# FFN hidden-weight exactness check reduced to an int8 wholeness test on raw blocks, with expert gates recomputed on a later schedule

A Trainium2 kernel in raw Bass, reviewed for correctness before it was run.

## The reference

~~~python
import numpy as np
import jax
import jax.numpy as jnp
def _softmax(x, axis=-1):
    return jax.nn.softmax(x, axis=axis)
def _gelu(x):
    return jax.nn.gelu(x, approximate=True)
def _silu(x):
    return jax.nn.silu(x)
def _sigmoid(x):
    return jax.nn.sigmoid(x)
def _layernorm(x, axis=-1, eps=1e-05):
    m = jnp.mean(x, axis=axis, keepdims=True)
    v = jnp.var(x, axis=axis, keepdims=True)
    return (x - m) / jnp.sqrt(v + eps)
def _scatter_add(tgt, idx, src, axis=0):
    return tgt.at[idx].add(src)
def _segment_sum(src, seg, n):
    return jax.ops.segment_sum(src, seg, n)
kernel_name = 'mk_decoder_postln_d1_seqx_r4_37e981'
def setup_inputs(seed: int=0):
    np.random.seed(seed)
    _w = jnp.asarray
    def _rec_inputs():
        import jax
        import jax.numpy as jnp
        _rk = jax.random.key(seed)
        x = -0.0005207 + 1.001 * jax.random.normal(jax.random.fold_in(_rk, 1), (16, 128, 256), jnp.float32)
        _lenS = 128 - jax.random.randint(jax.random.fold_in(_rk, 7), (16,), 0, max(1, 128 // 4) + 1, jnp.int32)
        _lenS2 = 128 - jax.random.randint(jax.random.fold_in(_rk, 8), (16,), 0, max(1, 128 // 4) + 1, jnp.int32)
        _ctx_512P = jax.random.normal(jax.random.fold_in(_rk, 11), (16, 16, 128), jnp.float32)
        _ctx_512c = jax.random.dirichlet(jax.random.fold_in(_rk, 511), 0.3 * jnp.ones((16,), jnp.float32), (16, 128))
        _ctx_512t = jnp.einsum('bsk,bkd->bsd', _ctx_512c, _ctx_512P)
        _ctx_512t = _ctx_512t * jax.lax.rsqrt(jnp.mean(jnp.square(_ctx_512t)) + 1e-12) * 0.953939
        ctx_512 = 0.502058 + 0.29099 * (_ctx_512t + 0.3 * jax.random.normal(jax.random.fold_in(_rk, 611), (16, 128, 128), jnp.float32))
        itok_BxS2xS_0_7 = jax.random.randint(jax.random.fold_in(_rk, 12), (16, 128, 128), 0, 8, jnp.int32)
        return (x, ctx_512, itok_BxS2xS_0_7)
    x, ctx_512, itok_BxS2xS_0_7 = _rec_inputs()
    def _L0_attn_setup():
        import jax, jax.numpy as jnp
        import numpy as np
        import math
        B, S, D, H, DH = (4, 512, 256, 8, 64)
        SCALE = 1.0 / math.sqrt(DH)
        EPS = 1e-08
        def _xavier(key, shape, gain):
            std = gain * np.sqrt(2.0 / (shape[0] + shape[1]))
            return (jax.random.normal(key, shape, jnp.float32) * std).astype(jnp.float32)
        def _stable_lse(a, b):
            m = jnp.maximum(a, b)
            return m + jnp.log1p(jnp.exp(-jnp.abs(a - b)))
        key = jax.random.key(seed)
        ks = jax.random.split(key, 7)
        return {'x': jax.random.normal(ks[0], (B, S, D), jnp.float32), 'W_q': _xavier(ks[1], (H * DH, D), 0.1), 'W_k': _xavier(ks[2], (H * DH, D), 0.1), 'W_v': _xavier(ks[3], (D, D), 1.0), 'W_alpha_w': jax.random.normal(ks[4], (H * DH, D), jnp.float32) * 0.01, 'W_alpha_b': jnp.ones((H * DH,), jnp.float32), 'W_o': _xavier(ks[5], (D, D), 0.1)}
    _L0_attn_all = _L0_attn_setup()
    _L0_attn_in = {k: v for k, v in _L0_attn_all.items() if k in ('W_q', 'W_k', 'W_v', 'W_alpha_w', 'W_alpha_b', 'W_o')}
    del _L0_attn_all
    def _L0_xattn_setup():
        import jax, jax.numpy as jnp
        import numpy as np
        key = jax.random.key(seed)
        k1, k2, k3, k4, k5 = jax.random.split(key, 5)
        B, K, S, E, I, D = (4, 2, 128, 8, 256, 512)
        x = jax.random.normal(k1, (B, S, I), dtype=jnp.float32)
        weights = jax.random.uniform(k2, (B, K, S), dtype=jnp.float32)
        ensembles = jax.random.randint(k3, (B, K, S), 0, E, dtype=jnp.int64)
        lim1 = float(np.sqrt(6.0 / (D + I)))
        proj_in = jax.random.uniform(k4, (E, D, I), dtype=jnp.float32, minval=-lim1, maxval=lim1)
        proj_out = jax.random.uniform(k5, (E, I, D), dtype=jnp.float32, minval=-lim1, maxval=lim1)
        return {'x': x, 'weights': weights, 'ensembles': ensembles, 'proj_in': proj_in, 'proj_out': proj_out}
    _L0_xattn_all = _L0_xattn_setup()
    _L0_xattn_in = {k: v for k, v in _L0_xattn_all.items() if k in ('proj_in', 'proj_out')}
    del _L0_xattn_all
    def _L0_ffn_setup():
        import jax, jax.numpy as jnp
        import numpy as np
        D_IN, D_HID = (256, 1024)
        def _ternary(key, shape):
            return jax.random.randint(key, shape, -1, 2).astype(jnp.float32)
        def _tlin(x, w, s):
            return jnp.einsum('bsi,oi->bso', x, w) * s
        key = jax.random.key(seed)
        ks = jax.random.split(key, 12)
        inv = lambda fan: 1.0 / np.sqrt(fan).astype(np.float32)
        return {'x': jax.random.normal(ks[0], (4, 512, D_IN), dtype=jnp.float32), 'w1_w': _ternary(ks[1], (D_HID, D_IN)), 'w1_s': jax.random.uniform(ks[2], (D_HID,), dtype=jnp.float32) * inv(D_IN), 'w2_w': _ternary(ks[3], (D_HID, D_IN)), 'w2_s': jax.random.uniform(ks[4], (D_HID,), dtype=jnp.float32) * inv(D_IN), 'h1_w': _ternary(ks[5], (D_HID, D_HID)), 'h1_s': jax.random.uniform(ks[6], (D_HID,), dtype=jnp.float32) * inv(D_HID), 'h2_w': _ternary(ks[7], (D_HID, D_HID)), 'h2_s': jax.random.uniform(ks[8], (D_HID,), dtype=jnp.float32) * inv(D_HID), 'w3_w': _ternary(ks[9], (D_IN, D_HID)), 'w3_s': jax.random.uniform(ks[10], (D_IN,), dtype=jnp.float32) * inv(D_HID)}
    _L0_ffn_all = _L0_ffn_setup()
    _L0_ffn_in = {k: v for k, v in _L0_ffn_all.items() if k in ('w1_w', 'w1_s', 'w2_w', 'w2_s', 'h1_w', 'h1_s', 'h2_w', 'h2_s', 'w3_w', 'w3_s')}
    del _L0_ffn_all
    return {'x': x, 'ctx_512': ctx_512, 'itok_BxS2xS_0_7': itok_BxS2xS_0_7, 'L0_attn_W_q': _L0_attn_in['W_q'], 'L0_attn_W_k': _L0_attn_in['W_k'], 'L0_attn_W_v': _L0_attn_in['W_v'], 'L0_attn_W_alpha_w': _L0_attn_in['W_alpha_w'], 'L0_attn_W_alpha_b': _L0_attn_in['W_alpha_b'], 'L0_attn_W_o': _L0_attn_in['W_o'], 'L0_xattn_proj_in': _L0_xattn_in['proj_in'], 'L0_xattn_proj_out': _L0_xattn_in['proj_out'], 'L0_ffn_w1_w': _L0_ffn_in['w1_w'], 'L0_ffn_w1_s': _L0_ffn_in['w1_s'], 'L0_ffn_w2_w': _L0_ffn_in['w2_w'], 'L0_ffn_w2_s': _L0_ffn_in['w2_s'], 'L0_ffn_h1_w': _L0_ffn_in['h1_w'], 'L0_ffn_h1_s': _L0_ffn_in['h1_s'], 'L0_ffn_h2_w': _L0_ffn_in['h2_w'], 'L0_ffn_h2_s': _L0_ffn_in['h2_s'], 'L0_ffn_w3_w': _L0_ffn_in['w3_w'], 'L0_ffn_w3_s': _L0_ffn_in['w3_s']}
def reference(x, ctx_512, itok_BxS2xS_0_7, L0_attn_W_q, L0_attn_W_k, L0_attn_W_v, L0_attn_W_alpha_w, L0_attn_W_alpha_b, L0_attn_W_o, L0_xattn_proj_in, L0_xattn_proj_out, L0_ffn_w1_w, L0_ffn_w1_s, L0_ffn_w2_w, L0_ffn_w2_s, L0_ffn_h1_w, L0_ffn_h1_s, L0_ffn_h2_w, L0_ffn_h2_s, L0_ffn_w3_w, L0_ffn_w3_s):
    import jax
    import jax.numpy as jnp
    def _L0_attn_ref(x, W_q, W_k, W_v, W_alpha_w, W_alpha_b, W_o):
        import jax, jax.numpy as jnp
        import numpy as np
        import math
        B, S, D, H, DH = (4, 512, 256, 8, 64)
        SCALE = 1.0 / math.sqrt(DH)
        EPS = 1e-08
        def _xavier(key, shape, gain):
            std = gain * np.sqrt(2.0 / (shape[0] + shape[1]))
            return (jax.random.normal(key, shape, jnp.float32) * std).astype(jnp.float32)
        def _stable_lse(a, b):
            m = jnp.maximum(a, b)
            return m + jnp.log1p(jnp.exp(-jnp.abs(a - b)))
        Bx, Sx, _ = x.shape
        q = (x @ W_q.T).reshape(Bx, Sx, H, DH)
        k = (x @ W_k.T).reshape(Bx, Sx, H, DH)
        v = x @ W_v.T
        b = (q * k).sum(-1) * SCALE
        alpha = (x @ W_alpha_w.T + W_alpha_b).reshape(Bx, Sx, H, DH)
        a = -jax.nn.softplus(alpha).sum(-1)
        vs = jnp.sign(v)
        vs = jnp.where(vs == 0, jnp.ones_like(vs), vs)
        vl = jnp.log(jnp.abs(v) + EPS)
        ln0 = b[:, 0]
        nm0 = b[:, 0, :, None] + vl[:, 0, None, :]
        sg0 = jnp.broadcast_to(vs[:, 0, None, :], nm0.shape)
        y0 = (sg0 * jnp.exp(nm0 - ln0[..., None])).sum(-2)
        def step(carry, inp):
            ln, nm, sg = carry
            a_t, b_t, vl_t, vs_t = inp
            ln = _stable_lse(a_t + ln, b_t)
            dec = a_t[..., None] + nm
            new = b_t[..., None] + vl_t[:, None, :]
            m = jnp.maximum(dec, new)
            ssum = sg * jnp.exp(dec - m) + vs_t[:, None, :] * jnp.exp(new - m)
            nsg = jnp.sign(ssum)
            nsg = jnp.where(nsg == 0, jnp.ones_like(nsg), nsg)
            nm = m + jnp.log(jnp.abs(ssum) + EPS)
            y = (nsg * jnp.exp(nm - ln[..., None])).sum(-2)
            return ((ln, nm, nsg), y)
        xs = (jnp.moveaxis(a[:, 1:], 1, 0), jnp.moveaxis(b[:, 1:], 1, 0), jnp.moveaxis(vl[:, 1:], 1, 0), jnp.moveaxis(vs[:, 1:], 1, 0))
        _, ys = jax.lax.scan(step, (ln0, nm0, sg0), xs)
        y = jnp.concatenate([y0[:, None, :], jnp.moveaxis(ys, 0, 1)], axis=1)
        return y @ W_o.T
    def _L0_xattn_ref(x, weights, ensembles, proj_in, proj_out):
        import jax, jax.numpy as jnp
        import numpy as np
        E = proj_in.shape[0]
        h = jax.nn.relu(jnp.einsum('edi,bsi->bsed', proj_in, x))
        o = jnp.einsum('eid,bsed->bsei', proj_out, h)
        onehot = jax.nn.one_hot(ensembles, E, dtype=x.dtype)
        gate = jnp.einsum('bks,bkse->bse', weights, onehot)
        return jnp.einsum('bsei,bse->bsi', o, gate)
    def _L0_ffn_ref(x, w1_w, w1_s, w2_w, w2_s, h1_w, h1_s, h2_w, h2_s, w3_w, w3_s):
        import jax, jax.numpy as jnp
        import numpy as np
        D_IN, D_HID = (256, 1024)
        def _ternary(key, shape):
            return jax.random.randint(key, shape, -1, 2).astype(jnp.float32)
        def _tlin(x, w, s):
            return jnp.einsum('bsi,oi->bso', x, w) * s
        h = jax.nn.silu(_tlin(x, w1_w, w1_s)) * _tlin(x, w2_w, w2_s)
        h = jax.nn.gelu(_tlin(h, h1_w, h1_s), approximate=False)
        h = jax.nn.gelu(_tlin(h, h2_w, h2_s), approximate=False)
        return _tlin(h, w3_w, w3_s)
    x = _layernorm(x + _L0_attn_ref(x, L0_attn_W_q, L0_attn_W_k, L0_attn_W_v, L0_attn_W_alpha_w, L0_attn_W_alpha_b, L0_attn_W_o), axis=-1)
    x = _layernorm(x + _L0_xattn_ref(x, ctx_512, itok_BxS2xS_0_7, L0_xattn_proj_in, L0_xattn_proj_out), axis=-1)
    x = _layernorm(x + _L0_ffn_ref(x, L0_ffn_w1_w, L0_ffn_w1_s, L0_ffn_w2_w, L0_ffn_w2_s, L0_ffn_h1_w, L0_ffn_h1_s, L0_ffn_h2_w, L0_ffn_h2_s, L0_ffn_w3_w, L0_ffn_w3_s), axis=-1)
    return x
_drawn_inputs = setup_inputs
def setup_inputs(seed=0):
    import zlib
    import numpy as np
    out = dict(_drawn_inputs(seed))
    spreads = {'L0_attn_W_alpha_b': (1.0, 0.2)}
    factors = {'L0_attn_W_q': 8.0,
     'L0_attn_W_k': 8.0,
     'L0_ffn_w1_w': 8.0,
     'L0_ffn_w1_s': 8.0,
     'L0_ffn_w2_w': 8.0,
     'L0_ffn_w2_s': 8.0,
     'L0_ffn_h1_w': 8.0,
     'L0_ffn_h1_s': 8.0,
     'L0_ffn_h2_w': 8.0,
     'L0_ffn_h2_s': 8.0,
     'L0_ffn_w3_w': 8.0,
     'L0_ffn_w3_s': 8.0}
    for name, (base, spread) in spreads.items():
        noise = np.random.default_rng([zlib.crc32(name.encode()), seed]).standard_normal(out[name].shape)
        drawn = base * np.exp(spread * noise) if base else spread * noise
        out[name] = jnp.asarray(drawn.astype(out[name].dtype))
    for name, factor in factors.items():
        out[name] = (out[name] * factor).astype(out[name].dtype)
    return out
~~~

## The kernel before

This version passed the check below.

Parts that the change does not touch are left out, as marked.

~~~python
import math
from contextlib import ExitStack
import numpy as np
import concourse.bass as bass
from concourse import mybir
F32 = mybir.dt.float32
F32R = mybir.dt.float32r
I32 = mybir.dt.int32
U16 = mybir.dt.uint16
ALU = mybir.AluOpType
ACT = mybir.ActivationFunctionType
AX_X = mybir.AxisListType.X
RMAX = bass.bass_isa.ReduceOp.max
P = 128
B, S, D = 16, 128, 256
H, DH = 8, 64
HD = H * DH
E, DX = 8, 512
F = 1024
DC, XC, FC = D // P, DX // P, F // P
J = 4
G = B // J
N = J * S
WP = 3 * HD + D
WX = DC * DX + XC * D
WF = 2 * DC * F + 2 * FC * F + FC * D
PIECE = 512
LN_EPS = 1e-5
EPS = 1e-8
SCALE = 1.0 / math.sqrt(DH)
LOWEST = -3.0e38
WARM = 8
VANISH = EPS * 2.0 ** -26
RAISED = 2.0 ** 40
HALF = F // 2
KH = HALF // P
PRODUCTS = 7
QUADS = 2 * KH
CHECKED = QUADS * PRODUCTS
W_PIECES = (2 * DC * F + FC * D) // PIECE
PAIRS = G // 2
TILES_A_PAIR = (2 * PRODUCTS + 4) * KH
assert S == P and B * H == P and HALF == PIECE and QUADS == 8 and W_PIECES == 2 * 6 and G == 2 * PAIRS
def decoder_kernel(nc, x, xT, wproj, wo, wv_rows, wo_rows, alpha_b, ctx, itok, wx, wffn, ffn_s, w3_s, out):
    with ExitStack() as stack:
        base = [16512]
        def region(nbytes):
            at = base[0]
            base[0] += nbytes
            return at
        def at(name, offset, shape, dt=F32):
            return nc.alloc_sbuf_tensor_at(name, [P, *shape], dt, offset=offset)
        def at_r(name, offset, shape):
            return at(name, offset, shape, F32R)
        def both(name, offset, shape):
            return at(name + "_r", offset, shape, F32R), at(name + "_f", offset, shape)
        def sem(name):
            return stack.enter_context(nc.semaphore(name))
        o_x, o_xh, o_xl = region(B * D * 4), region(B * D * 4), region(B * D * 4)
        o_w, o_ha, o_hb = region(WF * 4), region(2 * FC * N * 4), region(2 * FC * N * 4)
        x_tok = at("x_tok", o_x, [B, D])
        xT_hi = at_r("xT_hi", o_xh, [DC, B * S])
        xT_lo = at_r("xT_lo", o_xl, [DC, B * S])
        def small(name, shape, dt=F32):
            return at(name, region(-(-4 * math.prod(shape) // 32) * 32), shape, dt)
        gates, ident, scales = small("gates", [B, E]), small("ident", [P]), small("scales", [4, FC])
        expert_no = small("expert_no", [E])
# ... lines 68 to 75 left out
        o_stage = base[0]
        stage = small("stage", [2, PIECE])
        o_right = base[0]
        right = small("right", [2, D])
        assert base[0] <= 229344
        xs_hi = at_r("xs_hi", o_xh, [B, DC, S])
        xs_lo, x0T = both("xs_lo", o_xl, [B, DC, S])
        wp_hi = at_r("wp_hi", o_w, [DC, WP])
        wp_lo, wp_raw = both("wp_lo", o_w + 14336, [DC, WP])
        wo_hi = at_r("wo_hi", o_w + 28672, [DC, D])
        wo_lo, wo_raw = both("wo_lo", o_w + 30720, [DC, D])
        u_sb = at("u_sb", o_w, [B, D])
        vT_hi = at_r("vT_hi", o_w + 32768, [DC, B * S])
        vT_lo = at_r("vT_lo", o_w + 49152, [DC, B * S])
        ctx_sb = at("ctx_sb", o_w + 65536, [B, S])
        itok_sb = at("itok_sb", o_w + 73728, [B, S], I32)
        vp = at("vp", o_w + 81920, [2, N])
        masked_late = at("masked_late", o_w + 81920, [14, S])
        sgn = at("sgn", o_w + 86016, [N])
        bias_b = at("bias_b", o_w + 88064, [HD])
        q_sb, k_sb, qk, al, sp = (at(n, o_ha + 4096 * i, [2, HD]) for i, n in enumerate(["q_sb", "k_sb", "qk", "al", "sp"]))
        bT, aT, mT, decT, betT, eT, rT, BT, AT = (
# ... lines 98 to 101 left out
        v_size, v_sizes = at("v_size", o_ha + 29184, [N]), at("v_sizes", o_ha + 31232, [G * DC])
        v_rows = at("v_rows", o_w + 32768, [B, D])
        r_now, v_now, n_now, raw_now, mx_now, sg_now, w_row = (
            at(n, o_w + 49152 + 1024 * i, [D]) for i, n in enumerate(
                ["r_now", "v_now", "n_now", "raw_now", "mx_now", "sg_now", "w_row"]))
        r_heads = at("r_heads", o_w + 57344, [H, D])
        w_scratch = at("w_scratch", o_ha, [B, D])
        wx_both = at_r("wx_both", o_hb, [2, 2, WX])
        wx_hi, wx_lo = wx_both[:, 0], wx_both[:, 1]
        wx_raw = at("wx_raw", o_hb + 2 * WX * 4, [2, WX])
        hx_hi = at_r("hx_hi", o_ha, [2, XC, N])
        hx_lo = at_r("hx_lo", o_ha + 2 * XC * N * 4, [2, XC, N])
        raw_quads = at("raw_quads", o_w, [2, 4, PIECE])
        sums = at("sums", o_w + 16384, [2, 4, PIECE])
        rounded = at_r("rounded", o_w + 57344, [2, PIECE])
        neq = at("neq", o_w + 61440, [CHECKED + W_PIECES])
        wf_hi = at_r("wf_hi", o_w + 65536, [W_PIECES * PIECE])
        wring = [at_r(f"wring{n}", o_w + 32768 + 8192 * n, [KH, HALF]) for n in range(4)]
        hring = [at_r(f"hring{n}", o_w + 8192 * n, [KH, N]) for n in range(3)]
        y_s = at("y_s", o_w + 24576, [4, D])
        part_r, part = zip(*(both(f"part{n}", o_ha + 8192 * n, [KH, N]) for n in range(8)))
        xf_hi, xf_lo = at_r("xf_hi", o_xh, [DC, 2 * N]), at_r("xf_lo", o_xh + 8192, [DC, 2 * N])
        silu = at("silu", o_xl, [2, N])
        row_halves = at("row_halves", o_xl + 4096, [J, 2, D], U16)
        x_turned = at("x_turned", o_xl + 4096, [DC, N])
        turned_halves = at("turned_halves", o_stage, [J, 2, DC, S], U16)
        xn2 = at("xn2", o_xl + 10240, [J, D])
        s3_b = at("s3_b", o_xl + 14336, [D])
        wf_raw = at("wf_raw", o_w, [WF])
        xf_wide = at("xf_wide", o_xh, [DC, N])
        ha_wide, hb_wide = at("ha_wide", o_ha, [FC, N]), at("hb_wide", o_hb, [FC, N])
        y_wide = at("y_wide", o_right, [2, D])
        bank = [stack.enter_context(nc.psum_tensor(f"bank{i}", [P, 512], F32)) for i in range(8)]
        v_dram = nc.dram_tensor("v_dram", (B, S, D), F32, kind="Internal").ap()
        r_dram = nc.dram_tensor("r_dram", (P, S, D), F32, kind="Internal").ap()
        h_dram = nc.dram_tensor("h_dram", (2, PRODUCTS, P, KH, HALF), F32, kind="Internal").ap()
# ... lines 138 to 277 left out
        s_out_done = sem("out_done")
        block = stack.enter_context(nc.Block())
        def groups(eng, body, *more):
            with eng.Fori(0, G - 1) as g:
# ... lines 282 to 290 left out
                step(g, True)
            step(G - 1, False)
        def pairs_of_experts(eng, body):
            with eng.Fori(1, E // 2 - 1) as p:
                body(p, False)
            body(E // 2 - 1, True)
        IN, OUT = slice(0, DC * DX), slice(DC * DX, WX)
        W1, W2, W3 = 0, DC * F, 2 * DC * F
        H_AT = [2 * DC * F, 2 * DC * F + FC * F]
        W3_AT = 2 * DC * F + 2 * FC * F
        def quad(n):
            return divmod(n, KH)
        CHECKS = [("block", 0), ("block", 2), ("block", 3), ("sum", 0), ("sum", 1), ("sum", 2), ("sum", 3)]
        def checked(n, i):
            kind, at_ = CHECKS[i]
            return (raw_quads if kind == "block" else sums)[:, n % 2, at_]
        A1, B1 = bank[0:4], bank[4:8]
        PARTS = [dict(f11=0, f21=1, f12=2, f22=3, t1=4, t2=5, t4=6),
                 dict(f11=7, f21=4, f12=0, f22=1, t1=5, t2=2, t4=3),
                 dict(f11=6, f21=5, f12=7, f22=4)]
        MOVING = ["f11", "f21", "t2", "t1", "f12", "f22", "t4"]
        OF_W3 = ["f12", "f22", "f11", "f21"]
        def moving(i):
            layer, at_ = divmod(i, PRODUCTS)
            return layer, (OF_W3 if layer == 2 else MOVING)[at_]
        def summed(q, layer, name, k):
            return (q * 2 + layer) * 3 * KH + {"t1": 0, "t2": KH, "t3": 2 * KH}[name] + k + 1
        def fourth_done(q, layer, k):
            return (q * 2 + layer) * KH + k + 1
        def before_product(q, layer, i):
            return ((q * 2 + layer) * PRODUCTS + i) * KH
        COLS = {"q": (0, HD), "k": (HD, HD), "a": (2 * HD, HD), "v": (3 * HD, D)}
        UBANK = [bank[i] for i in (1, 2, 4, 5)]
        DBANK = [bank[i] for i in (2, 3, 6, 7)]
        def x_bank(g, j):
            if isinstance(g, int) and g == 0:
                return bank[j][:, 0:D]
            return bank[4 + j // 2][:, j % 2 * D:j % 2 * D + D]
        def norm_bank(n0, j):
            return bank[(0, 1, 4, 5)[j] if isinstance(n0, int) and n0 == 0 else 4 + j][:, 0:D]
        def row_products_dma(sp_, rows, done):
            with sp_.Fori(0, D) as i:
# ... lines 333 to 363 left out
        def step_path(dve):
# ... lines 365 to 409 left out
            dve.wait_ge(s_c_ok, 2)
        @block.sync
        def _(sp_):
            def load_first(e):
# ... lines 414 to 443 left out
            with sp_.Else():
                sp_.nop()
            def load_expert(e, expert, units):
                sp_.wait_ge(s_up_mm, units * XC)
                sp_.dma_start(wx_raw[:, e, IN], wx[bass.ds(expert, 1), :, IN].rearrange("e p w -> p (e w)")).then_inc(wx_in[e][0], 16)
                sp_.wait_ge(s_down_mm, (units + 2) * J)
                sp_.dma_start(wx_raw[:, e, OUT], wx[bass.ds(expert, 1), :, OUT].rearrange("e p w -> p (e w)")).then_inc(wx_in[e][1], 16)
            load_expert(0, 2, 7)
            def load_quad(n):
                layer, k = quad(n)
                if n >= 2:
                    sp_.wait_ge(s_sum, 4 * (n - 1))
                    sp_.wait_ge(s_sum_cmp, PRODUCTS * (n - 2) + 3 + 2)
                    sp_.wait_ge(blocks_out[n % 2], 48 * (n // 2))
                for half in range(2):
                    c0 = H_AT[layer] + (half * KH + k) * F
                    sp_.dma_start(raw_quads[:, n % 2, 2 * half:2 * half + 2].rearrange("p h m -> p (h m)"), wffn[:, c0:c0 + F]).then_inc(stage_in[n % 2], 16)
            def store_blocks(n):
                layer, k = quad(n)
                sp_.wait_ge(stage_in[n % 2], 32 * (n // 2) + 32)
                sp_.dma_start(h_dram[layer, 0:2, :, k].rearrange("i p m -> p i m"), raw_quads[:, n % 2, 0:4:2]).then_inc(blocks_out[n % 2], 16)
                sp_.dma_start(h_dram[layer, 6, :, k], raw_quads[:, n % 2, 3]).then_inc(blocks_out[n % 2], 16)
            def store_sums(n):
                layer, k = quad(n)
                sp_.wait_ge(s_sum, 4 * n + 4)
                sp_.dma_start(h_dram[layer, 2:6, :, k].rearrange("i p m -> p i m"), sums[:, n % 2]).then_inc(blocks_out[n % 2], 16)
            def load_product(n):
                if n >= 4:
                    sp_.wait_ge(s_h_mm, (n - 3) * KH)
                layer, i = divmod(n % (2 * PRODUCTS), PRODUCTS)
                sp_.dma_start(wring[n % 4][:, :, :].bitcast(F32), h_dram[layer, i]).then_inc(wring_in[n % 4], 16)
            for p in range(1, E // 2):
                last = p == E // 2 - 1
                for u in range(8):
                    if not last:
# ... lines 479 to 481 left out
                        if u % 2 == 0:
                            if n + 1 < QUADS:
                                load_quad(n + 1)
                            store_blocks(n)
                        else:
                            store_sums(n)
                    elif u < 6:
                        for i in range(2):
                            n = u * 2 + i
                            sp_.wait_ge(s_stage_used, n + 1)
                            c0 = n * PIECE if n < W3 // PIECE else W3_AT + n * PIECE - W3
                            sp_.dma_start(stage[:, i], wffn[:, c0:c0 + PIECE]).then_inc(stage_in[i], 16)
                    if u == 0:
                        load_expert(1, p * 2 + 1, p * 8)
                    if u == 4 and not last:
                        load_expert(0, p * 2 + 2, p * 8 + 4)
                    if u == 1 and last:
                        for i in range(2):
                            sp_.wait_ge(blocks_out[i], 48 * QUADS // 2)
                        for n in range(3):
                            load_product(n)
# ... lines 503 to 562 left out
        def _(pool):
# ... lines 564 to 639 left out
                    if further and j == 2:
                        root(g + 2)
                    right_added(g * 2 + 1, g, j)
                    if last and j == 0:
                        expert_low(0, 2, (2, 3))
            root(1)
            for g in range(G):
                step(g, g < G - 2, g == G - 1)
            def block_sum(n, i):
                if i == 0:
                    pool.wait_ge(stage_in[n % 2], 32 * (n // 2) + 32)
                    if n >= 2:
                        pool.wait_ge(s_sum_cmp, PRODUCTS * (n - 1) + 2)
                        pool.wait_ge(blocks_out[n % 2], 48 * (n // 2))
                else:
                    pool.wait_ge(s_sum, 4 * n + i)
                (a11, a21, a12, a22), (s2, s1, s3, s4) = ([t[:, n % 2, k] for k in range(4)] for t in (raw_quads, sums))
                o, a, b, op = [(s1, a21, a22, ALU.add), (s2, s1, a11, ALU.subtract), (s3, a11, a21, ALU.subtract), (s4, a12, s2, ALU.subtract)][i]
                pool.tensor_tensor(o, a, b, op).then_inc(s_sum, 1)
            def pair(p, last):
                for u in range(8):
                    for j in range(J):
                        right_added(p * 8 + u, u % G, j)
                        if u == 1:
                            expert_low(1, p * 2 + 1, (j,))
# ... lines 665 to 717 left out
        def _(act):
# ... lines 719 to 725 left out
            def high_half(t):
                tile = lambda x_: x_[:, bass.ds(t, 1)].rearrange("p o c s -> p (o c) s")
                act.activation(tile(xs_hi), tile(x0T), ACT.Copy).then_inc(s_xs_hi_ok, 1)
            def high_v(n, g, c):
                round_v(n, g, c)
                size_v(n, c)
            def round_v(n, g, c):
                act.wait_ge(s_v_out, n + 3)
                act.activation(vT_hi[:, c, bass.ds(g * N, N)], vp[:, c], ACT.Copy).then_inc(s_vhi_ok, 1)
            def size_v(n, c):
                act.wait_ge(s_vsize_ok, n + 2)
                act.activation(v_size[:, :], vp[:, c], ACT.Abs, accum_out=v_sizes[:, bass.ds(n, 1)]).then_inc(s_vsize_ok, 1)
            for n, name in enumerate("aqkv"):
                c0, cn = COLS[name]
                for c in range(DC):
                    act.wait_ge(s_wa_in if name == "a" and c == 0 else wp_in[n], 16)
                    act.activation(wp_hi[:, c, c0:c0 + cn], wp_raw[:, c, c0:c0 + cn], ACT.Copy).then_inc(s_wp_hi_ok, 1)
                    if n == 0 and c == 0:
                        act.wait_ge(s_x01_in, 16)
# ... lines 745 to 760 left out
            def project(g, first, last):
                for j in range(J):
# ... lines 763 to 773 left out
                    act.wait_ge(s_qk_ok, t + 1)
                    act.activation(q_sb[:, r], bank[r * 3 + 1][:, :], ACT.Copy).then_inc(s_q_out, 1)
                    if j < J - 2 or not last:
                        logarithm(t, r)
                        act.wait_ge(s_k_mm, t + 1)
                        act.activation(k_sb[:, r], bank[r * 3 + 2][:, :], ACT.Copy).then_inc(s_k_out, 1)
                    if j == J - 2 and last:
                        exponential(t + 1, 1 - r)
# ... lines 782 to 788 left out
                    elif not first and not last:
                        for part in wx_in[0]:
                            act.wait_ge(part, 16)
                        a = bass.ds(((g - 1) * 2 + j // 3) * (WX // 4), WX // 4)
                        act.activation(wx_hi[:, 0, a], wx_raw[:, 0, a], ACT.Copy).then_inc(s_wxhi_ok, 1)
                    if j == 0 and last:
                        act.wait_ge(s_wo_in, 16)
                        act.activation(wo_hi[:, :, :], wo_raw[:, :, :], ACT.Copy).then_inc(s_wo_hi_ok, 1)
            groups_behind(act, project)
            def expert_high(e, n, parts=range(4)):
                for c in parts:
                    if c % 2 == 0:
                        act.wait_ge(wx_in[e][c // 2], (n - e) * 8 + 16)
                    a = slice(c * WX // 4, (c + 1) * WX // 4)
                    act.activation(wx_hi[:, e, a], wx_raw[:, e, a], ACT.Copy).then_inc(s_wxhi_ok, 1)
            def copy_u(t):
                act.wait_ge(s_u_mm, t + 1)
                act.activation(u_sb[:, t], UBANK[t % 4][:, 0:D], ACT.Copy).then_inc(s_u_out, 1)
            n = (G - 1) * DC
            def raw_sign(c):
# ... lines 809 to 836 left out
            def halves_x(g):
                for j in range(J):
                    act.wait_ge(s_xT_mm, g * J + (j if g == 0 else j // 2 * 2 + 1) + 1)
                    act.activation(xT_hi[:, :, bass.ds((g * J + j) * S, S)], x_bank(g, j).rearrange("p (c s) -> p c s", c=DC),
                                   ACT.Copy).then_inc(s_xThi_ok, 1)
            def relu(unit, place, c, b):
                act.wait_ge(s_up_mm, unit * XC + c + 1)
                act.wait_ge(s_down_mm, (unit + 1) * J)
                act.activation(hx_hi[:, place, c], bank[b][:, :], ACT.Relu).then_inc(s_relu_ok, 1)
            def right_half(unit, g, j, expert):
                act.wait_ge(s_gated_ok, unit * J + j + 5)
                act.wait_ge(s_row_ok, unit * J + j + 3)
                gate = gates[:, bass.ds(g * J + j, 1), bass.ds(expert, 1)].rearrange("p b e -> p (b e)")
                act.activation(right[:, j % 2], DBANK[j][:, D:2 * D], ACT.Copy, scale=gate).then_inc(s_right_ok, 1)
            def step(g, front):
                for c in range(XC):
# ... lines 853 to 876 left out
            def keep(n0):
                for j in range(J):
                    act.wait_ge(s_f_xn, n0 + j + 1)
                    act.activation(x_tok[:, bass.ds(n0 + j, 1)].rearrange("p o d -> p (o d)"), xn2[:, j], ACT.Copy).then_inc(s_f_keep, 1)
            def norm2_T(n0, x, done=s_f_xhi):
                for j in range(J):
                    act.wait_ge(s_f_T, n0 + j + 1)
                    src = norm_bank(n0, j).rearrange("p (c s) -> p c s", c=DC)
                    act.activation(x[:, :, j * S:j * S + S], src, ACT.Copy).then_inc(done, 1)
            def round_checked(p, u, i):
                n = u // 2
                if i == 0:
                    act.wait_ge(stage_in[n % 2], ((p - 1) * 2 + n // 2) * 32 + 32)
                if i >= 3:
                    act.wait_ge(s_sum, ((p - 1) * 4 + n) * 4 + (2, 1, 3, 4)[i - 3])
                act.wait_ge(s_sum_cmp, ((p - 1) * 4 + n) * PRODUCTS + i + 1)
                act.activation(rounded[:, (n * PRODUCTS + i) % 2], checked(n, i), ACT.Copy).then_inc(s_sum_rounded, 1)
            def pair(p, last):
                for u in range(8):
                    for c in range(XC):
                        if u < 7 or not last:
                            relu(p * 8 + u + 1, (u + 1) % 2, c, c % 2)
                        if u == 7 and last and c == 2:
                            norm2_T(0, xf_hi)
                        if u == 7 and last and c == 3:
                            keep(0)
                        if c > 0:
                            right_half(p * 8 + u, u % G, c - 1, p * 2 + u // G)
                        else:
                            right_half(p * 8 + u - 1, (u - 1) % G, J - 1, p * 2 + (u - 1) // G)
                        if u == 1:
                            expert_high(1, p * 2 + 1, (c,))
                        if u == 5 and not last:
                            expert_high(0, p * 2 + 2, (c,))
                        if not last and c < (3 if u % 2 == 0 else 4):
                            round_checked(p, u, c if u % 2 == 0 else 3 + c)
            pairs_of_experts(act, pair)
            right_half(E * G - 1, G - 1, J - 1, E - 1)
            act.wait_ge(s_wide_f, 1)
            wide = act.value_load(wide_flag[0:1, 0:1], min_val=0, max_val=1)
            def x_high(g, x):
                at_ = 0 if x is xf_wide else g % 2 * N
                for j in range(J):
                    act.wait_ge(s_f_words, (g - 1) * J + j + 1)
                    act.activation(x[:, :, at_ + j * S:at_ + j * S + S], x_turned[:, :, j * S:j * S + S], ACT.Copy).then_inc(s_f_xhi, 1)
            def gate_unit(n, b):
                act.wait_ge(s_f_hf, n + 3)
                act.activation(silu[:, n % 2], b, ACT.Silu, scale=scales[:, 0, n % FC:n % FC + 1]).then_inc(s_f_silu, 1)
            def centred_row(row, j, mean, at_, root):
                act.wait_ge(s_e_neg, at_)
                act.activation(xn2[:, j], row, ACT.Identity, bias=mean).then_inc(s_e_cent, 1)
                act.wait_ge(s_e_rstd, root)
            def last_rows(g, done, before=0):
                for j in range(J - 1):
                    row = x_tok[:, g * J + j]
                    centred_row(row, j, neg_mean[:, j:j + 1], (before > 0) + 1 + j // 2, done + 1 + j // 2)
                    act.wait_ge(s_e_cent, before + j + 1)
                    act.activation(row, xn2[:, j], ACT.Copy, scale=rstd[:, j:j + 1]).then_inc(s_e_xs, 1)
            def rows_before():
                for j in range(2):
                    row = x_tok[:, (G - 1) * J + j]
                    centred_row(row, j, neg_again[:, j:j + 1], 1, 3)
                    act.wait_ge(s_e_cent, j + 1)
                    act.activation(row, xn2[:, j], ACT.Copy, scale=rstd_again[:, j:j + 1]).then_inc(s_e_xs, 1)
            def ffn_wide(g, first, last):
                for n in range(3 * FC):
                    layer, m = divmod(n, FC)
                    act.wait_ge(s_f_mm, (g * 3 * FC + n) + 1)
                    if layer == 0:
# ... lines 946 to 950 left out
                    if n == 2 * FC - 1 and not last:
                        keep((g + 1) * J)
                        for j in range(J):
                            act.wait_ge(s_f_words, g * J + j + 1)
                            act.activation(xf_wide[:, :, j * S:j * S + S], x_turned[:, :, j * S:j * S + S], ACT.Copy).then_inc(s_f_xhi, 1)
                if last:
                    last_rows(g, g)
            def high(q, i, k):
                layer, name = moving(i)
                at_ = PARTS[layer]
                n = q * (TILES_A_PAIR // KH) + i
                if n >= 3:
# ... lines 963 to 976 left out
                else:
                    act.wait_ge(s_h_act, (q * 2 + layer - 1) * 16 + {"f11": 0, "f22": 4, "f12": 8, "f21": 12}[name] + k + 1)
                act.activation(hring[n % 3][:, k], part[at_[name]][:, k], ACT.Copy).then_inc(s_h_hi, 1)
            def snap(q, layer, i, m):
                act.wait_ge(s_h_mm, before_product(q, layer, i) + m + 1)
                o = part[PARTS[layer + 1][{0: "f11", 2: "f12", 3: "f22"}[i]]][:, m]
                act.activation(o, (B1 if i == 3 else A1)[m][:, :], ACT.Copy).then_inc(s_h_snap, 1)
            def curved(q, layer, name, m):
                o = part[PARTS[layer + 1][name]][:, m]
# ... lines 986 to 988 left out
                else:
                    act.wait_ge(s_h_add, (q * 2 + layer) * 3 * KH + at_ + m + 1)
                chunk = m + KH * (name in ("f21", "f22"))
                act.activation(o, A1[m][:, :] if at_ is None else o, ACT.Gelu, scale=scales[:, 2 + layer, chunk:chunk + 1]).then_inc(s_h_act, 1)
            def ffn(q):
                for n in range(2 * q * FC, 2 * q * FC + 2 * FC):
# ... lines 995 to 1055 left out
        def _(pe):
# ... lines 1057 to 1279 left out
            def ffn(q):
# ... lines 1281 to 1295 left out
                for layer in range(2):
                    for i in range(PRODUCTS):
# ... lines 1298 to 1302 left out
                        for m in range(KH):
# ... lines 1304 to 1324 left out
                            mm.then_inc(s_h_mm, 1)
                def rows(at_, part_, k, j, into):
                    tile_n = q * (TILES_A_PAIR // KH) + 2 * PRODUCTS + part_
                    a, w = slice(j * S, j * S + S), wf_hi[:, W3 + (part_ % 2 * KH + k) * D:W3 + (part_ % 2 * KH + k) * D + D]
# ... lines 1329 to 1365 left out
        def _(dve):
# ... lines 1367 to 1387 left out
            dve.wait_ge(s_const_ok, 2)
            def gate(b, e, scratch):
                dve.scalar_tensor_tensor(
                    out=scratch, in0=itok_sb[:, bass.ds(b, 1)].rearrange("p b k -> p (b k)"), scalar=expert_no[:, bass.ds(e, 1)],
# ... lines 1392 to 1540 left out
            def rest():
# ... lines 1542 to 1555 left out
                def gated(unit, g, j, expert, back=J):
                    dve.wait_ge(s_down_mm, unit * J + j + 1 + 2 * J)
                    dve.wait_ge(s_gated_ok, unit * J + j + 1)
                    dve.wait_ge(s_row_ok, unit * J + j + 1 + J - back)
                    gate = gates[:, bass.ds(g * J + j, 1), bass.ds(expert, 1)].rearrange("p b e -> p (b e)")
                    dve.scalar_tensor_tensor(out=group_row(g, j), in0=DBANK[j][:, 0:D], scalar=gate, in1=group_row(g, j),
                                             op0=ALU.mult, op1=ALU.add).then_inc(s_gated_ok, 1)
                def rows_added(g, c):
                    residual(g, c, s_res_ok, s_bn_ok)
                    if c == XC - 1:
                        norm_means(g * J, s_bn_ok, s_mv_ok, s_ve_ok)
                def step(g, front, further):
                    for c in range(XC):
                        if c == 3 and front:
                            halves_x(g + 1)
                        low(g * 2 + 1, 1, c, c % 2)
                        if c == 0 and front:
                            norm_apply(lambda j: group_row(g + 1, j), lambda j: group_row(g + 1, j), g + 1, s_rstd_ok, s_xn_ok)
                        gated(g * 2, g, c, 0)
                        for e in range(2, 4):
                            gate(g * J + c, e, masked_late[:, c * 2 + e - 2])
                    for c in range(XC):
                        low(g * 2 + 2, 0, c, c % 2)
                        if further:
                            rows_added(g + 2, c)
                        gated(g * 2 + 1, g, c, 1)
                        if front:
                            for e in range(2):
                                gate((g + 1) * J + c, e, masked_late[:, c * 2 + e])
                for j in range(J):
                    if j % 2 == 0:
                        dve.wait_ge(s_root_first, j // 2 + 1)
                    dve.tensor_scalar(group_row(0, j), group_row(0, j), mv[:, j, 0:1], rstd[:, j:j + 1], ALU.subtract, ALU.mult).then_inc(s_xn_ok, 1)
# ... lines 1589 to 1599 left out
                    step(g, True, True)
                step(G - 2, True, False)
                step(G - 1, False, False)
                def take_piece(u, i):
                    n = u * 2 + i
                    a = wf_hi[:, n * PIECE:n * PIECE + PIECE]
                    dve.wait_ge(stage_in[i], 32 * QUADS // 2 + (n - i) * 8 + 16)
                    dve.tensor_copy(a, stage[:, i]).then_inc(s_st_cmp, 1)
                    dve.wait_ge(s_st_cmp, n + 1)
                    dve.scalar_tensor_tensor(out=stage[:, i], in0=stage[:, i], scalar=1.0, in1=a.bitcast(F32),
                                             op0=ALU.mult, op1=ALU.not_equal, accum_out=neq[:, CHECKED + n:CHECKED + n + 1]).then_inc(s_stage_used, 1)
                def compare(t):
                    n, i = divmod(t, PRODUCTS)
                    dve.wait_ge(s_sum_rounded, t + 1)
                    a = rounded[:, t % 2]
                    dve.scalar_tensor_tensor(out=a, in0=checked(n, i), scalar=1.0, in1=a.bitcast(F32),
                                             op0=ALU.mult, op1=ALU.not_equal, accum_out=neq[:, t:t + 1]).then_inc(s_sum_cmp, 1)
                def norm2_stats(n0):
                    for j in range(J):
                        dve.bn_stats(bn[:, j], x_tok[:, bass.ds(n0 + j, 1)].rearrange("p o d -> p (o d)")).then_inc(s_f_bn, 1)
                    norm_means(n0, s_f_bn, s_f_mv, s_f_ve)
                def norm2_apply(n0, g):
                    norm_apply(lambda j: x_tok[:, bass.ds(n0 + j, 1)].rearrange("p o d -> p (o d)"), lambda j: xn2[:, j], g, s_f_rstd, s_f_xn)
                def norm2_low(n0):
                    for j in range(J):
                        dve.wait_ge(s_f_xhi, n0 + j + 1)
                        src = norm_bank(n0, j).rearrange("p (c s) -> p c s", c=DC)
                        cols = slice(j * S, j * S + S)
                        dve.tensor_tensor(xf_lo[:, :, cols], src, xf_hi[:, :, cols].bitcast(F32), ALU.subtract).then_inc(s_f_xlo, 1)
                def pair(p, last):
                    for u in range(8):
                        for c in range(XC):
                            if u < 7 or not last:
                                low(p * 8 + u + 1, (u + 1) % 2, c, c % 2)
                            if u == 7 and c == 2 and last:
                                norm2_low(0)
                            gated(p * 8 + u, u % G, c, p * 2 + u // G, B)
                            if u == 6 and c == 2 and last:
                                norm2_apply(0, 0)
                                dve.wait_ge(s_wide_mm, 1)
                                dve.tensor_scalar(wide_flag[0:1, :], bank[5][0:1, 0:1], 0.0, None, ALU.is_gt).then_inc(s_wide_f, 1)
                            t = ((p - 1) * 4 + u // 2) * PRODUCTS
                            if c == 0 and u % 2 == 0 and t > 0 and (not last or u == 0):
                                compare(t - 1)
                            if c > 0 and not last:
                                compare(t + (0 if u % 2 == 0 else 3) + c - 1)
                            if c < 2 and last and u < 6:
                                take_piece(u, c)
                            if not last:
                                gate(u * 2 + c // 2, p * 2 + 2 + c % 2, masked_late[:, c])
                        if u == 5 and last:
                            dve.wait_ge(s_stage_used, W_PIECES + 2)
                            dve.wait_ge(s_sum_cmp, CHECKED + 2)
                            dve.tensor_reduce(wide_col[:, :], neq[:, :], AX_X, ALU.max).then_inc(s_wide_c, 1)
                            dve.wait_ge(s_row_ok, (p * 8 + 5) * J + 4)
                            norm2_stats(0)
                        if u == 6 and last:
                            dve.wait_ge(s_row_ok, (p * 8 + 6) * J + 4)
                            norm2_stats(J)
                for p in range(1, E // 2):
                    pair(p, p == E // 2 - 1)
                def norm2_halves(g):
# ... lines 1662 to 1678 left out
                def ffn_wide(g, first, last):
                    for n in range(3 * FC):
                        layer, m = divmod(n, FC)
                        if layer == 0:
                            dve.wait_ge(s_f_silu, g * FC + m + 1)
# ... lines 1684 to 1751 left out
                def first_sum(q, layer, k):
                    at_ = PARTS[layer]
                    dve.wait_ge(s_f_hf, (q * 2 + 1) * FC + k + 1 + 4) if layer == 0 else dve.wait_ge(s_h_act, q * 2 * 16 + 8 + k + 1)
                    dve.tensor_tensor(part[at_["t1"]][:, k], part[at_["f12"]][:, k], part[at_["f11"]][:, k], ALU.subtract).then_inc(s_h_sum, 1)
                def second_sum(q, layer, k):
                    at_ = PARTS[layer]
                    dve.wait_ge(s_h_sum, summed(q, layer, "t1", k))
                    if layer == 0:
                        dve.wait_ge(s_f_hf, (q * 2 + 1) * FC + KH + k + 1 + 4)
                    dve.tensor_tensor(part[at_["t2"]][:, k], part[at_["f22"]][:, k], part[at_["t1"]][:, k], ALU.subtract).then_inc(s_h_sum, 1)
                def fourth_sum(q, layer, k):
                    at_ = PARTS[layer]
                    dve.wait_ge(s_h_sum, summed(q, layer, "t2", k))
                    if layer == 1:
                        dve.wait_ge(s_h_act, q * 2 * 16 + 12 + k + 1)
                    dve.tensor_tensor(part[at_["t4"]][:, k], part[at_["f21"]][:, k], part[at_["t2"]][:, k], ALU.subtract).then_inc(s_h_fourth, 1)
                def third_sum(q, layer, k):
                    at_ = PARTS[layer]
                    dve.wait_ge(s_h_sum, summed(q, layer, "t2", k))
                    dve.tensor_tensor(part[at_["f12"]][:, k], part[at_["f22"]][:, k], part[at_["f12"]][:, k], ALU.subtract).then_inc(s_h_sum, 1)
                def block_11(q, layer, m):
                    o = part[PARTS[layer + 1]["f11"]][:, m]
# ... lines 1774 to 1972 left out
def kernel(**inputs):
# ... lines 1974 to 1977 left out
    for name, array in laid_out(inputs).items():
        arrays[f"in_{name}"] = array
        args.append(nc.dram_tensor(f"in_{name}", array.shape, mybir.dt.from_np(array.dtype), kind="ExternalInput").ap())
    args.append(nc.dram_tensor("out_0", (B, S, D), F32, kind="ExternalOutput").ap())
# ... lines 1982 to 1984 left out
~~~

## The change

The kernel decides at run time whether the fast FFN path is exact for the hidden weights. Instead of rounding and comparing three blocks and four block sums per quad, it converts the four raw blocks to int8 and compares them with the originals, because sums of such whole numbers need no check of their own. This cuts the checks from seven to four per quad and frees the sums buffer from the comparison. The VectorE work is then evened out by computing each expert's gates one row per slot, four units before use, so that expert 7 is done in the last pair.

~~~diff
--- before.py
+++ after.py
@@ -6,8 +6,9 @@
 F32 = mybir.dt.float32
 F32R = mybir.dt.float32r
 I32 = mybir.dt.int32
 U16 = mybir.dt.uint16
+I8 = mybir.dt.int8
 ALU = mybir.AluOpType
 ACT = mybir.ActivationFunctionType
 AX_X = mybir.AxisListType.X
 RMAX = bass.bass_isa.ReduceOp.max
@@ -35,9 +36,9 @@
 HALF = F // 2
 KH = HALF // P
 PRODUCTS = 7
 QUADS = 2 * KH
-CHECKED = QUADS * PRODUCTS
+CHECKED = QUADS * 4
 W_PIECES = (2 * DC * F + FC * D) // PIECE
 PAIRS = G // 2
 TILES_A_PAIR = (2 * PRODUCTS + 4) * KH
 assert S == P and B * H == P and HALF == PIECE and QUADS == 8 and W_PIECES == 2 * 6 and G == 2 * PAIRS
@@ -112,9 +113,9 @@
         hx_hi = at_r("hx_hi", o_ha, [2, XC, N])
         hx_lo = at_r("hx_lo", o_ha + 2 * XC * N * 4, [2, XC, N])
         raw_quads = at("raw_quads", o_w, [2, 4, PIECE])
         sums = at("sums", o_w + 16384, [2, 4, PIECE])
-        rounded = at_r("rounded", o_w + 57344, [2, PIECE])
+        whole, unequal = at("whole", o_w + 57344, [2, PIECE], I8), at("unequal", o_w + 58368, [PIECE])
         neq = at("neq", o_w + 61440, [CHECKED + W_PIECES])
         wf_hi = at_r("wf_hi", o_w + 65536, [W_PIECES * PIECE])
         wring = [at_r(f"wring{n}", o_w + 32768 + 8192 * n, [KH, HALF]) for n in range(4)]
         hring = [at_r(f"hring{n}", o_w + 8192 * n, [KH, N]) for n in range(3)]
@@ -299,12 +300,8 @@
         H_AT = [2 * DC * F, 2 * DC * F + FC * F]
         W3_AT = 2 * DC * F + 2 * FC * F
         def quad(n):
             return divmod(n, KH)
-        CHECKS = [("block", 0), ("block", 2), ("block", 3), ("sum", 0), ("sum", 1), ("sum", 2), ("sum", 3)]
-        def checked(n, i):
-            kind, at_ = CHECKS[i]
-            return (raw_quads if kind == "block" else sums)[:, n % 2, at_]
         A1, B1 = bank[0:4], bank[4:8]
         PARTS = [dict(f11=0, f21=1, f12=2, f22=3, t1=4, t2=5, t4=6),
                  dict(f11=7, f21=4, f12=0, f22=1, t1=5, t2=2, t4=3),
                  dict(f11=6, f21=5, f12=7, f22=4)]
@@ -452,9 +449,9 @@
             def load_quad(n):
                 layer, k = quad(n)
                 if n >= 2:
                     sp_.wait_ge(s_sum, 4 * (n - 1))
-                    sp_.wait_ge(s_sum_cmp, PRODUCTS * (n - 2) + 3 + 2)
+                    sp_.wait_ge(s_sum_cmp, 4 * (n - 1) + 2)
                     sp_.wait_ge(blocks_out[n % 2], 48 * (n // 2))
                 for half in range(2):
                     c0 = H_AT[layer] + (half * KH + k) * F
                     sp_.dma_start(raw_quads[:, n % 2, 2 * half:2 * half + 2].rearrange("p h m -> p (h m)"), wffn[:, c0:c0 + F]).then_inc(stage_in[n % 2], 16)
@@ -648,9 +645,8 @@
             def block_sum(n, i):
                 if i == 0:
                     pool.wait_ge(stage_in[n % 2], 32 * (n // 2) + 32)
                     if n >= 2:
-                        pool.wait_ge(s_sum_cmp, PRODUCTS * (n - 1) + 2)
                         pool.wait_ge(blocks_out[n % 2], 48 * (n // 2))
                 else:
                     pool.wait_ge(s_sum, 4 * n + i)
                 (a11, a21, a12, a22), (s2, s1, s3, s4) = ([t[:, n % 2, k] for k in range(4)] for t in (raw_quads, sums))
@@ -886,12 +882,10 @@
             def round_checked(p, u, i):
                 n = u // 2
                 if i == 0:
                     act.wait_ge(stage_in[n % 2], ((p - 1) * 2 + n // 2) * 32 + 32)
-                if i >= 3:
-                    act.wait_ge(s_sum, ((p - 1) * 4 + n) * 4 + (2, 1, 3, 4)[i - 3])
-                act.wait_ge(s_sum_cmp, ((p - 1) * 4 + n) * PRODUCTS + i + 1)
-                act.activation(rounded[:, (n * PRODUCTS + i) % 2], checked(n, i), ACT.Copy).then_inc(s_sum_rounded, 1)
+                act.wait_ge(s_sum_cmp, ((p - 1) * 4 + n) * 4 + i + 1)
+                act.activation(whole[:, i % 2], raw_quads[:, n % 2, i], ACT.Copy).then_inc(s_sum_rounded, 1)
             def pair(p, last):
                 for u in range(8):
                     for c in range(XC):
                         if u < 7 or not last:
@@ -907,10 +901,10 @@
                         if u == 1:
                             expert_high(1, p * 2 + 1, (c,))
                         if u == 5 and not last:
                             expert_high(0, p * 2 + 2, (c,))
-                        if not last and c < (3 if u % 2 == 0 else 4):
-                            round_checked(p, u, c if u % 2 == 0 else 3 + c)
+                        if not last and c < 2:
+                            round_checked(p, u, u % 2 * 2 + c)
             pairs_of_experts(act, pair)
             right_half(E * G - 1, G - 1, J - 1, E - 1)
             act.wait_ge(s_wide_f, 1)
             wide = act.value_load(wide_flag[0:1, 0:1], min_val=0, max_val=1)
@@ -1571,10 +1565,9 @@
                         low(g * 2 + 1, 1, c, c % 2)
                         if c == 0 and front:
                             norm_apply(lambda j: group_row(g + 1, j), lambda j: group_row(g + 1, j), g + 1, s_rstd_ok, s_xn_ok)
                         gated(g * 2, g, c, 0)
-                        for e in range(2, 4):
-                            gate(g * J + c, e, masked_late[:, c * 2 + e - 2])
+                        gate(g * J + c, 2, masked_late[:, 4 + c])
                     for c in range(XC):
                         low(g * 2 + 2, 0, c, c % 2)
                         if further:
                             rows_added(g + 2, c)
@@ -1608,12 +1601,12 @@
                     dve.wait_ge(s_st_cmp, n + 1)
                     dve.scalar_tensor_tensor(out=stage[:, i], in0=stage[:, i], scalar=1.0, in1=a.bitcast(F32),
                                              op0=ALU.mult, op1=ALU.not_equal, accum_out=neq[:, CHECKED + n:CHECKED + n + 1]).then_inc(s_stage_used, 1)
                 def compare(t):
-                    n, i = divmod(t, PRODUCTS)
+                    n, i = divmod(t, 4)
                     dve.wait_ge(s_sum_rounded, t + 1)
-                    a = rounded[:, t % 2]
-                    dve.scalar_tensor_tensor(out=a, in0=checked(n, i), scalar=1.0, in1=a.bitcast(F32),
+                    dve.wait_ge(s_sum_cmp, t + 2)
+                    dve.scalar_tensor_tensor(out=unequal[:, :], in0=raw_quads[:, n % 2, i], scalar=1.0, in1=whole[:, i % 2],
                                              op0=ALU.mult, op1=ALU.not_equal, accum_out=neq[:, t:t + 1]).then_inc(s_sum_cmp, 1)
                 def norm2_stats(n0):
                     for j in range(J):
                         dve.bn_stats(bn[:, j], x_tok[:, bass.ds(n0 + j, 1)].rearrange("p o d -> p (o d)")).then_inc(s_f_bn, 1)
@@ -1637,17 +1630,14 @@
                             if u == 6 and c == 2 and last:
                                 norm2_apply(0, 0)
                                 dve.wait_ge(s_wide_mm, 1)
                                 dve.tensor_scalar(wide_flag[0:1, :], bank[5][0:1, 0:1], 0.0, None, ALU.is_gt).then_inc(s_wide_f, 1)
-                            t = ((p - 1) * 4 + u // 2) * PRODUCTS
-                            if c == 0 and u % 2 == 0 and t > 0 and (not last or u == 0):
-                                compare(t - 1)
-                            if c > 0 and not last:
-                                compare(t + (0 if u % 2 == 0 else 3) + c - 1)
+                            if 0 < c < 3 and not last:
+                                compare(((p - 1) * 4 + u // 2) * 4 + u % 2 * 2 + c - 1)
                             if c < 2 and last and u < 6:
                                 take_piece(u, c)
-                            if not last:
-                                gate(u * 2 + c // 2, p * 2 + 2 + c % 2, masked_late[:, c])
+                            if not last or u < G:
+                                gate(u % G * J + c, p * 2 + 1 + u // G, masked_late[:, c])
                         if u == 5 and last:
                             dve.wait_ge(s_stage_used, W_PIECES + 2)
                             dve.wait_ge(s_sum_cmp, CHECKED + 2)
                             dve.tensor_reduce(wide_col[:, :], neq[:, :], AX_X, ALU.max).then_inc(s_wide_c, 1)
~~~

## The check

The check is the build for the chip, then a run in the instruction-level simulator with its race detector on. The run must end, and the outputs must be finite and agree with the reference within bounds. The ways it can end:

A. it passes
B. a data race: two accesses to the same memory (SBUF, PSUM or DRAM) that nothing orders, a PSUM bank conflict among them
C. a semaphore race: a wait that different increments can meet, or an increment or clear that is not ordered with a wait and can change what the wait sees
D. deadlock or hang: instructions wait on each other for ever, whether the build finds the cycle, the simulator stops, or the run times out
E. NaN or inf turns up in an output or on the way
F. wrong values: finite, but they differ from the reference by more than the check allows
G. a read of memory that was never written or still holds another tile's data, or an access out of bounds
H. the build refuses the kernel: no space, an operand or instruction that the hardware rules do not allow, or a check of the builder such as low-precision accumulation
I. the chip stops the program with an error

## The review, before the run

**Check counts.** `s_sum_cmp` starts at 2, since the old and new final waits are `CHECKED + 2`. Compares run for p = 1, 2, eight u and two c, which is 32 = `QUADS * 4`. The last t is 31, so the final wait for 34 is met.

**`whole`.** Slot `i % 2` equals `t % 2`. ACT waits for t+1, so compare(t-2) is done. Safe.

**`unequal`.** It is rewritten by every compare on DVE. The added `dve.wait_ge(s_sum_cmp, t + 2)` orders it after compare(t-1). Safe.

**`raw_quads`.** `load_quad(n)` waits for `4 * (n - 1) + 2`, which is every compare of quad n-2. ACT's reads precede those, and `s_sum` and `blocks_out` cover Pool and the stores. Safe.

**`sums`.** Only Pool and the store DMA use it now, and `blocks_out` at `48 * (n // 2)` covers reuse. Dropping Pool's wait is sound.

**Deadlock.** `round_checked` for c = 0, 1 precedes the compares at c = 1, 2. Each needs only compares of the previous u. No cycle found.

**Space and dtype.** `whole` ends at +58368, `unequal` at +60416, and `neq` starts at +61440. Weights are 0 or ±8, exact in int8.

**Gate timing.** Expert `p*2+1+u//G` is computed four units before `gated` uses it. Expert 2 comes from `step`. All 16 rows of experts 2 to 7 are covered.

**`masked_late` in `step`.** Reuse of slots 4 to 7 is at least two iterations apart. At distance two, `gated` waits on a down product that should need the preceding `low`. That looks ordered.

**Least trusted: the gates in the last pair.** `if not last or u < G` now runs `gate` beside `take_piece`. `wf_hi` starts at o_w+65536, exactly where `ctx_sb` lies. `itok_sb` is at +73728 and `masked_late` at +81920. Each piece is 2048 bytes.
- Pieces 0 to 3 are `ctx_sb`, four batches each.
- Pieces 4 to 7 are `itok_sb`.
- Piece 8 is `masked_late[0..3]`.

Formerly no gate ran after p = 2, so the overlay was free.

At p=3, u=0, c=0, `take_piece(0, 0)` replaces `ctx_sb` for batches 0–3 before `gate(0, 7, ...)` runs. By u=1 all of `ctx_sb` is gone. Assuming the elided operand of `gate` is `ctx_sb`, expert 7's gates become sums of w1 entries. Those are finite but grossly wrong. These reads are ordered by `dve.wait_ge(s_st_cmp, n + 1)`, so they are not races themselves.

The same overlay gives accesses that nothing orders:
- At u=3, c=3, `gate(15, 7, masked_late[:, 3])` writes bytes inside piece 8.
- At u=4, c=0, `take_piece(4, 0)` copies over them.
- The waits between reach only earlier work. `gated(28, 0)` waits for gated(27, 0) and for down products that should need only `low(28, 3)`, issued before that gate.
- `stage_in[0]` depends on `s_stage_used >= 9`, which is piece 6, used at u=3, c=0.
- The `s_st_cmp` wait comes after the copy.

One iteration earlier, gate(11) at u=2, c=3 reads `itok_sb[11]` and `take_piece(3, 0)` overwrites it with no covering wait.

Both accesses of each pair are on VectorE. The Trainium skill's VectorE page says the drain is not a data-visibility fence between instructions with no semaphore. The kernel treats same-engine overwrites as needing order: many slots for a scratch output, and the new t+2 wait for a throwaway tile. A detector going by semaphores would report this before outputs are compared. If it accepts program order on one engine, the run ends with wrong values.

Chances: A 2%, B 54%, C 1%, D 2%, E 1%, F 36%, G 2%, H 2%, I 0%.

Forecast: B

## The result

The version read memory that it had not written, or went out of bounds.

~~~text
RuntimeError: Attempt to read data for sbuf tensor ctx_sb_83 (id: 40) accessed memory that's potentially conflicting with
  - wf_hi_127 (line 53, 
~~~

## The repair

A later version passed the same check. Against the failing version:

~~~diff
--- before.py
+++ after.py
@@ -1629,20 +1629,22 @@
                             gated(p * 8 + u, u % G, c, p * 2 + u // G, B)
                             if u == 6 and c == 2 and last:
                                 norm2_apply(0, 0)
                                 dve.wait_ge(s_wide_mm, 1)
                                 dve.tensor_scalar(wide_flag[0:1, :], bank[5][0:1, 0:1], 0.0, None, ALU.is_gt).then_inc(s_wide_f, 1)
                             if 0 < c < 3 and not last:
                                 compare(((p - 1) * 4 + u // 2) * 4 + u % 2 * 2 + c - 1)
                             if c < 2 and last and u < 6:
                                 take_piece(u, c)
-                            if not last or u < G:
+                            if not last:
                                 gate(u % G * J + c, p * 2 + 1 + u // G, masked_late[:, c])
+                            if p == 2 and c % 2 == 0:
+                                gate(u * 2 + c // 2, E - 1, masked_late[:, 4 + c])
                         if u == 5 and last:
                             dve.wait_ge(s_stage_used, W_PIECES + 2)
                             dve.wait_ge(s_sum_cmp, CHECKED + 2)
                             dve.tensor_reduce(wide_col[:, :], neq[:, :], AX_X, ALU.max).then_inc(s_wide_c, 1)
                             dve.wait_ge(s_row_ok, (p * 8 + 5) * J + 4)
                             norm2_stats(0)
                         if u == 6 and last:
                             dve.wait_ge(s_row_ok, (p * 8 + 6) * J + 4)
                             norm2_stats(J)
~~~

## Why

**The lines.** The change replaced the guard on the gate computation in DVE's `pair`:

`if not last or u < G:`
`gate(u % G * J + c, p * 2 + 1 + u // G, masked_late[:, c])`

The old guard was `if not last:`, with gates two experts ahead: 4 and 5 in p = 1, 6 and 7 in p = 2. No gate ran in p = 3, the last pair. The new schedule reaches 3 and 4 in p = 1 and 5 and 6 in p = 2, so expert 7 is computed in p = 3 at u = 0 to 3.

**The overlay.** By p = 3 the gate inputs are being replaced.
- `ctx_sb = at("ctx_sb", o_w + 65536, [B, S])` is 16 rows of 512 bytes, from +65536 to +73728.
- `wf_hi = at_r("wf_hi", o_w + 65536, [W_PIECES * PIECE])` starts at the same byte and is 24576 bytes long. It covers `ctx_sb`, `itok_sb` and everything after them up to +90112, `masked_late` included.

`take_piece(u, c)` writes piece n = 2u + c of `wf_hi`, 2048 bytes; pieces 0 to 3 each cover four rows of `ctx_sb`.

**Order of events.** At p = 3, u = 0, c = 0 the body calls `take_piece(u, c)` first. `dve.tensor_copy(a, stage[:, i])` puts piece 0 over `ctx_sb` rows 0 to 3. A few lines later the same trip calls `gate(0, 7, masked_late[:, 0])`, which needs row 0. Those bytes now hold `wf_hi`, and the simulator refuses the read: `Attempt to read data for sbuf tensor ctx_sb_83 (id: 40) accessed memory that's potentially conflicting with` `wf_hi_127`.

By count, this is the first such read. The remaining rows would fare no better. Rows 4 to 7 are read at u = 1 after piece 1, rows 8 to 11 at u = 2 after piece 2, and rows 12 to 15 at u = 3 after piece 3. All 16 context reads for expert 7 come too late. Rows 13 to 15 of `itok_sb` are also covered by piece 7 before they are read.

**The repair.** It is one hunk, and both edits in it are needed.
- `if not last:` removes every gate from p = 3, so nothing reads `ctx_sb` or `itok_sb` there once `wf_hi` is being filled.
- That alone would leave expert 7 without gates, although `gated` uses it at p = 3, u = 4 to 7. The added `if p == 2 and c % 2 == 0:` with `gate(u * 2 + c // 2, E - 1, masked_late[:, 4 + c])` supplies them: eight u times c = 0 and 2 gives batches 0 to 15.

This cures the fault, because the gates are now computed from the real inputs before the overlay begins, and the later version passed.

**What has nothing to do with it.** The int8 wholeness test, the check count of 32, and the changed waits in `load_quad` and `block_sum` are all untouched by the repair and passed with it. So is the single gate in `step`, though it is what moves expert 3 into the pairs and so the later experts back.

**What is not settled.** The message is cut off and names no reading instruction, and the operand lines of `gate` are left out. No printed line reads `ctx_sb`; that `gate` does is inferred from the reference, the message and the repair. Whether the failing version would also have been reported for races on `masked_late` or `itok_sb` was not run.

## On a chip

It would do harm on a chip: expert 7's gates would be computed from w1 weights in place of the context weights, giving wrong outputs with nothing to signal it. This rests on the offsets and program order in the code, with `dve.wait_ge(s_st_cmp, n + 1)` making the `wf_hi` bytes land first; not run on a chip.

## The review in hindsight

The review named the cause exactly: `wf_hi` starts where `ctx_sb` lies, and at p=3, u=0, c=0 `take_piece(0, 0)` replaces batches 0–3 before `gate(0, 7, ...)` runs. It then chose B instead of G, and gave G only 2%.

The statements "Those are finite but grossly wrong" and "so they are not races themselves" both hold by the code. The step that went wrong is what was drawn from them: an ordered read of replaced bytes was taken to be something only the output comparison could catch. The refusal of a read through a tensor whose bytes another tensor now holds was not weighed, although such a read is just what it had found.

Its own trip counts should have shown the order of failures. The clobbered `ctx_sb` read is at u=0, c=0, while the unordered pairs behind its forecast are at u=2 to u=3 and u=3 to u=4. Even if those are races, the run comes to the bad read first. The run does not show whether they would have been reported.

## What to carry to other kernels

When a change moves work to a later trip, list every tensor that work reads and find the first write to any tensor laid over the same offsets; the read must stay before that write, and something must order the two. Where both are issued by one engine, compare them first by trip number and by line order inside the loop body. A semaphore that orders overwrite before read does not make the read valid: the simulator here stops at a read through a tensor whose bytes another tensor has taken, before any output is compared. When several faults are found, also ask which one the run reaches first; here the reported one was on the earliest trip.
